# A change to a kernel

A Trainium2 kernel in raw Bass. Each change is traced through the code before it is run; then its result is given, and at the end why.

## The inputs

From the reference program:

~~~python
kernel_name = 'mk_adj_preln_d2_adj_r2_c30c23'
~~~

The reference program's inputs, by name, type and shape:

~~~text
x: float32 [8, 1024, 128]
adj: float32 [1024, 1024]
L0_gnn_W: float32 [128, 128]
L0_gnn_b_lin: float32 [128]
L0_gnn_b: float32 [128]
L1_gnn_Wc: float32 [128, 128]
L1_gnn_bc: float32 [128]
L1_gnn_g1: float32 [128]
L1_gnn_be1: float32 [128]
L1_gnn_Wq: float32 [128, 128]
L1_gnn_Wk: float32 [128, 128]
L1_gnn_Wv: float32 [128, 128]
L1_gnn_Wo: float32 [128, 128]
L1_gnn_bo: float32 [128]
L1_gnn_g2: float32 [128]
L1_gnn_be2: float32 [128]
L1_gnn_W1: float32 [128, 256]
L1_gnn_b1: float32 [256]
L1_gnn_W2: float32 [256, 128]
L1_gnn_b2: float32 [128]
L1_gnn_g3: float32 [128]
L1_gnn_be3: float32 [128]
~~~

## The kernel

This version passes the check below. Parts that the changes do not touch are left out, as marked.

~~~python
from contextlib import ExitStack
import concourse.bass as bass
from concourse import mybir
F32 = mybir.dt.float32
BF16 = mybir.dt.bfloat16
FP8 = mybir.dt.float8e4
ALU = mybir.AluOpType
ACT = mybir.ActivationFunctionType
AX = mybir.AxisListType
P = 128
B, N, D, H = 8, 1024, 128, 4
T = N // P
HALF = N // 2
HT = T // 2
HD = D // H
HID = 2 * D
HC = HID // P
EPS = 1e-5
FAR = 2.0 ** 100
# ... lines 20 to 27 stand in the diff
            if not (last and s in prep) and not (first and s in post)]
def bc(ap, n):
    return ap.rearrange("p (k o) -> p k o", o=1).to_broadcast([ap.shape[0], ap.shape[1], n])
def build(nc, x, adj, W, b_lin, b, Wc, bcv, g1, be1, Wq, Wk, Wv, Wo, bo, g2, be2, W1, b1, W2, b2, g3, be3, out):
    x1_dram = nc.dram_tensor("after_block1", (B, N, D), F32, kind="Internal").ap()
    with ExitStack() as ctx:
        sb = lambda n, s, d: ctx.enter_context(nc.sbuf_tensor(n, s, d))
        banks = ctx.enter_context(nc.psum_tensor("banks", [P, 8, HALF], F32))
        shared = {
            "ident": sb("ident", [P, P], F32),
            "neg_half": sb("neg_half", [P, T], F32),
            "adjT": sb("adjT", [P, T, N], FP8),
            "off": sb("off", [P, T, N], BF16),
            "two_over_lam": sb("two_over_lam", [P, 1], F32),
        }
        block1(nc, x, adj, W, b_lin, b, x1_dram, banks, shared)
        block2(nc, x1_dram, Wc, bcv, g1, be1, Wq, Wk, Wv, Wo, bo, g2, be2, W1, b1, W2, b2, g3, be3, out, banks, shared)
def arrivals(bt, par):
    return (bt // 2 + 1 if isinstance(bt, int) else (bt - par) // 2 + 1) * 16
# ... lines 47 to 50 left out
def block1(nc, x, adj, W, b_lin, b, x1_dram, banks, shared):
    with ExitStack() as ctx:
# ... lines 53 to 65 left out
        xin = sb("xin", [P, 2, T, D], F32)
# ... lines 67 to 78 left out
        stats = sb("stats", [P, T, 6], F32)
# ... lines 80 to 99 left out
        x_in = [sem(f"x_in{k}") for k in range(2)]
# ... lines 101 to 111 left out
        rstd_done = sem("rstd_done")
        h0_done = sem("h0_done")
# ... lines 114 to 122 left out
        thi_ready = sem("thi_ready")
        ptlo_done = sem("ptlo_done")
        pthi_done = sem("pthi_done")
        av_done = sem("av_done")
        oT_done = sem("oT_done")
        rden_done = sem("rden_done")
        y_done = sem("y_done")
        tot_done = sem("tot_done")
        v_step = sem("v_step")
        v_ready = sem("v_ready")
        fin_step = sem("fin_step")
        lam_done = sem("lam_done")
        held_pool = sem("held_pool")
        held_dve = sem("held_dve")
        held_sp = sem("held_sp")
# ... lines 138 to 145 stand in the diff
            return {u: [s for s in AUX1[u] if s in order] for u in AUX1}, order
        def base(bt):
            if isinstance(bt, int):
                return 6 if bt == 0 else 4 + PER * bt
            return bt * PER + 4
        def batches(eng, body):
            body(0, 0, 0)
            with eng.Fori(0, (B - 2) // 2) as i:
                for k in (1, 2):
                    body(i * 2 + k, k % 2, None)
            body(B - 1, (B - 1) % 2, B - 1)
        block = ctx.enter_context(nc.Block())
        @block.sync
        def _(sp):
            def hold(s, value):
                sp.wait_ge(s, value)
                sp.sem_inc(held_sp, 1)
            sp.sem_inc(x1_out, 16)
            sp.dma_start(xin[:, 0], rows(x[0])).then_inc(x_in[0], 16)
            for t in range(T):
                sp.dma_start(adj_f[:, t, :], adj[P * t:P * (t + 1), :]).then_inc(adj_in[t], 16)
            sp.dma_start(w_sb[:, :], W).then_inc(consts_in, 16)
            sp.dma_start(blin_col[:, :], b_lin.rearrange("(d o) -> d o", o=1)).then_inc(consts_in, 16)
            sp.dma_start(b_row[:, :], across(b)).then_inc(consts_in, 16)
            sp.dma_start(xin[:, 1], rows(x[1])).then_inc(x_in[1], 16)
            def body(bt, par, bk):
                if bk != 0:
                    pieces, order = lists(bk)
                    hold(aux_free, base(bt) + order.index("ot1") + 1)
                    sp.dma_start(rows(x1_dram[bt - 1] if isinstance(bt, int) else
                                      x1_dram[bass.ds(bt - 1, 1)].rearrange("o n d -> (o n) d")),
                                 xn[:, :, :]).then_inc(x1_out, 16)
            def load(bt, par):
                hold(xb_done, bt * 1)
                sp.dma_start(xin[:, 1 - par], rows(x[bt + 1] if isinstance(bt, int) else
                             x[bass.ds(bt + 1, 1)].rearrange("o n d -> (o n) d"))).then_inc(x_in[1 - par], 16)
            with sp.Fori(0, (B - 2) // 2) as i:
                for k in (1, 2):
                    load(i * 2 + k, k % 2)
                    body(i * 2 + k, k % 2, None)
            body(B - 1, (B - 1) % 2, B - 1)
            _, order = lists(B - 1)
            sp.wait_ge(aux_free, base(B - 1) + len(order) + 2)
            sp.dma_start(rows(x1_dram[B - 1]), xn[:, :, :]).then_inc(x1_out, 16)
            sp.wait_ge(x1_out, 16 * (B + 1))
        @block.gpsimd
        def _(pool):
            for m in (ident, identb, far_diag):
                nc.gpsimd.memset(m[:, :], 0.0).then_inc(zeroed, 1)
            nc.gpsimd.memset(ones[:, :], 1.0).then_inc(zeroed, 1)
            nc.gpsimd.memset(neg_half[:, :], -0.5).then_inc(zeroed, 1)
# ... lines 197 to 201 left out
            def hold(s, value):
                pool.wait_ge(s, value)
                pool.sem_inc(held_pool, 1)
            def split_v(n, m):
                if m is not None:
                    hold(v_step, n)
                nc.gpsimd.tensor_scalar(vp[:, :, 0], v[:, :], 1.0, 0.0, ALU.mult, ALU.add).then_inc(v_step, 1)
                hold(v_step, n + 1)
                nc.gpsimd.tensor_tensor(vr1[:, :], v[:, :], vp[:, :, 0], ALU.subtract).then_inc(v_step, 1)
                hold(v_step, n + 2)
                nc.gpsimd.tensor_scalar(vp[:, :, 1], vr1[:, :], 1.0, 0.0, ALU.mult, ALU.add).then_inc(v_step, 1)
                hold(v_step, n + 3)
                nc.gpsimd.tensor_tensor(vp[:, :, 2], vr1[:, :], vp[:, :, 1], ALU.subtract).then_inc(v_step, 1)
                hold(v_step, n + 4)
                pool.sem_inc(v_ready, 1)
            def ln_scale(n):
                hold(mv_done, n * 1 + 1)
                nc.gpsimd.tensor_scalar(ve[:, :], mv[:, :, 1], 1.0, EPS, ALU.mult, ALU.add).then_inc(ve_done, 1)
# ... lines 220 to 226 stand in the diff
            split_v(0, None)
# ... lines 228 to 235 stand in the diff
                if bk is None or bk > 1:
                    hold(aux_free, base(bt))
# ... lines 238 to 249 stand in the diff
                                nc.gpsimd.tensor_tensor(vsum[:, :], v[:, :], y[:, :], ALU.add).then_inc(v_step, 1)
                        if s == "norm":
# ... lines 252 to 258 stand in the diff
            act.sem_inc(oT_done, 1)
            for j in range(T):
# ... lines 261 to 269 stand in the diff
            def prep(s, value, par):
                if s in ("h0T0", "h0T1"):
                    k = int(s[-1])
                    act.wait_ge(aux_ready, value)
                    nc.scalar.activation(h0T[:, HALF * k:HALF * (k + 1)], aux, ACT.Copy).then_inc(aux_free, 1)
                if s in ("hT0", "hT1"):
                    k = int(s[-1])
                    act.wait_ge(aux_ready, value)
                    nc.scalar.activation(hT[:, par, HALF * k:HALF * (k + 1)], aux, ACT.Identity, bias=blin_col[:, 0:1])\
                        .then_inc(aux_free, 1)
                if s in ("hrow0", "hrow1"):
                    k = int(s[-1])
                    act.wait_ge(aux_ready, value)
                    nc.scalar.activation(hrow[:, par, HT * k:HT * (k + 1), :].rearrange("p t d -> p (t d)"), aux, ACT.Copy)\
# ... lines 284 to 290 stand in the diff
                act.wait_ge(max_done, U + 1)
                if not isinstance(U, int) or U >= 2:
                    act.wait_ge(thi_ready, U - 1)
                nc.scalar.activation(prob[:, u % 2, :], scores[u % 2], ACT.Exp, bias=nmax[:, u:u + 1],
                                     accum_out=den[:, par, u:u + 1]).then_inc(exp_done, 1)
            def evac_hi(ub, u):
                U = ub * T + u
                act.wait_ge(thi_ready, U + 1)
                g = u // GROUP
                if u % GROUP == 0 and (not isinstance(U, int) or U >= 2 * GROUP):
                    act.wait_ge(av_done, ub * 2 + g - 1)
                c = P * (u % GROUP)
                nc.scalar.activation(pt[:, g, HT:T, c:c + P],
                                     banks[:, BANK_T + 1, :].rearrange("p (t n) -> p t n", t=HT), ACT.Copy)\
                    .then_inc(pthi_done, 1)
            def copy_out(g, half, value):
                act.wait_ge(av_done, g + 1)
                if value is not None:
                    act.wait_ge(aux_ready, value)
                nc.scalar.activation(oT[:, HALF * half:HALF * (half + 1)], obank, ACT.Copy).then_inc(oT_done, 1)
# ... lines 311 to 319 stand in the diff
                    if bk != 0 or u >= 2:
                        evac_hi(bt if u >= 2 else bt - 1, (u - 2) % T)
                    if u == 1 and bk != 0:
                        copy_out(bt * 2 - 2, 0, base(bt))
                    if u == 5 and bk != 0:
# ... lines 325 to 330 stand in the diff
                evac_hi(B - 1, u)
            _, order = lists(B - 1)
            copy_out(2 * B - 2, 0, base(B - 1) + len(order))
            copy_out(2 * B - 1, 1, None)
        @block.vector
        def _(dve):
            def hold(s, value):
                dve.wait_ge(s, value)
                dve.sem_inc(held_dve, 1)
# ... lines 340 to 357 stand in the diff
            dve.wait_ge(sym_ready, T)
            for j in range(T):
                nc.vector.tensor_scalar(off[:, j, :], off[:, j, :], -1.0, 1.0, ALU.mult, ALU.add).then_inc(off_ready, 1)
            dve.wait_ge(off_ready, T)
            def mask_unit(U, u):
                dve.wait_ge(s_ready, U + 1)
                if not isinstance(U, int) or U >= 2:
                    hold(masked, U - 1)
                nc.vector.scalar_tensor_tensor(out=z[:, u % 2, :], in0=scores[u % 2], scalar=0.0, in1=off[:, u, :],
                                               op0=ALU.is_equal, op1=ALU.max).then_inc(z_done, 1)
            def max_unit(U, u):
                hold(masked, U + 1)
                if not isinstance(U, int) or U >= T:
                    hold(exp_done, U - T + 1)
                nc.vector.tensor_reduce(nmax[:, u:u + 1], scores[u % 2], AX.X, ALU.max, negate=True).then_inc(max_done, 1)
            def evac_lo(ub, u):
                U = ub * T + u
                hold(tlo_ready, U + 1)
                g = u // GROUP
                if u % GROUP == 0 and (not isinstance(U, int) or U >= 2 * GROUP):
                    dve.wait_ge(av_done, ub * 2 + g - 1)
                c = P * (u % GROUP)
# ... lines 380 to 394 stand in the diff
                    nc.vector.tensor_reduce(tot[:, :], aux[:, 0:T], AX.X, ALU.add).then_inc(fin_step, 1)
                    hold(fin_step, bt * 2 + 1)
                    dve.sem_inc(aux_free, 1)
                    nc.vector.tensor_scalar(tot2[:, :], tot[:, :], TINY, None, ALU.max).then_inc(fin_step, 1)
                    hold(fin_step, bt * 2 + 2)
                    nc.vector.reciprocal(rtot[:, :], tot2[:, :]).then_inc(tot_done, 1)
            def output(s, value, n, par):
                k = int(s[-1])
                if k == 0:
                    hold(exp_done, (n + 1) * T)
                    nc.vector.reciprocal(rden[:, :], den[:, par, :]).then_inc(rden_done, 1)
                    hold(rden_done, n * 1 + 1)
                    if not isinstance(n, int) or n > 0:
                        hold(x1_out, n * 16 + 16)
                hold(aux_ready, value)
                hold(xb_done, n * 1 + 1)
                for q in range(HT):
                    t = HT * k + q
                    ins = nc.vector.scalar_tensor_tensor(out=xn[:, t, :], in0=aux[:, P * q:P * (q + 1)], scalar=rden[:, t:t + 1],
                                                         in1=xb[:, par, t, :], op0=ALU.mult, op1=ALU.add)
                ins.then_inc(aux_free, 1)
# ... lines 416 to 433 stand in the diff
            for u in (T - 2, T - 1):
                evac_lo(B - 1, u)
            for k in range(2):
                output(f"ot{k}", end + k + 1, B - 1, (B - 1) % 2)
            dve.wait_ge(aux_ready, end + 3)
            nc.vector.tensor_reduce(y[:, :], aux[:, 0:3 * T].rearrange("p (t k) -> p t k", k=3), AX.X, ALU.add)\
                .then_inc(aux_free, 1)
            dve.wait_ge(aux_free, end + 3)
            nc.vector.tensor_tensor_reduce(junk[:, :], v[:, :], y[:, :], 1.0, 0.0, ALU.mult, ALU.add, nd[:, 0:1])\
                .then_inc(fin_step, 1)
            nc.vector.tensor_tensor_reduce(junk2[:, :], v[:, :], v[:, :], 1.0, 0.0, ALU.mult, ALU.add, nd[:, 1:2])\
                .then_inc(fin_step, 1)
            dve.wait_ge(aux_ready, end + 4)
            nc.vector.tensor_copy(fin[:, 0:2], aux[:, 0:2]).then_inc(fin_step, 1)
            n = 2 * B + 3
# ... lines 449 to 459 left out
            dve.wait_ge(off_ready, 2 * T)
        @block.tensor
        def _(pe):
            pe.wait_ge(idents, 3)
            for j in range(T):
                if j == 0:
                    pe.wait_ge(adj_bf, T)
                if j >= 4:
                    pe.wait_ge(adjT_copied, j - 3)
                for i in range(T):
                    ins = nc.tensor.transpose(banks[:, j % 4, :].bitcast(BF16)[:, P * i:P * (i + 1)],
                                              off[:, i, P * j:P * (j + 1)], identb[:, :])
                ins.then_inc(adjT_ready, 1)
            def prep(s, value, par, n):
                k = int(s[-1])
# ... lines 475 to 481 stand in the diff
                if s in ("hT0", "hT1"):
                    ins = nc.tensor.matmul(aux, w_sb[:, :], h0T[:, HALF * k:HALF * (k + 1)], start=True, stop=True)
                if s in ("hrow0", "hrow1"):
                    for q in range(HT):
                        t = HT * k + q
                        ins = nc.tensor.transpose(aux[:, P * q:P * (q + 1)], hT[:, par, P * t:P * (t + 1)], ident[:, :])
                ins.then_inc(aux_ready, 1)
            def power(s, value, n):
                pe.wait_ge(aux_free, value - 1)
                pe.wait_ge(v_ready, n) if s != "norm" else pe.wait_ge(v_step, n)
                if s == "norm":
                    nc.tensor.matmul(aux[:, 0:T], ones[:, :], vsum[:, :], start=True, stop=True).then_inc(aux_ready, 1)
                    return
                for j in range(T):
                    for i in range(T):
                        ins = nc.tensor.matmul(aux[:, 3 * j:3 * j + 3], sym[:, i, P * j:P * (j + 1)], vp[:, i, :],
                                               start=(i == 0), stop=(i == T - 1))
                ins.then_inc(aux_ready, 1)
# ... lines 500 to 512 left out
            def lower_unit(U, u):
                pe.wait_ge(z_done, U + 1)
                for k in range(2):
                    ins = nc.tensor.matmul(scores[u % 2][:, HALF * k:HALF * (k + 1)], far_diag[:, :],
                                           z[:, u % 2, HALF * k:HALF * (k + 1)], start=False, stop=True, skip_group_check=True)
                ins.then_inc(masked, 1)
            def transpose_unit(U, u):
                pe.wait_ge(exp_done, U + 1)
                for half, (free, ready) in enumerate(((ptlo_done, tlo_ready), (pthi_done, thi_ready))):
                    if not isinstance(U, int) or U >= 1:
                        pe.wait_ge(free, U * 1)
                    for q in range(HT):
                        t = HT * half + q
                        ins = nc.tensor.transpose(banks[:, BANK_T + half, P * q:P * (q + 1)],
                                                  prob[:, u % 2, P * t:P * (t + 1)], ident[:, :])
                    ins.then_inc(ready, 1)
            def values_chunk(g, gpar, par, c):
                if c == 0:
                    pe.wait_ge(ptlo_done, (g + 1) * GROUP)
                    pe.wait_ge(pthi_done, (g + 1) * GROUP)
                    pe.wait_ge(oT_done, g + 1)
                for j in (2 * c, 2 * c + 1):
                    ins = nc.tensor.matmul(obank, hrow[:, par, j, :], pt[:, gpar, j, :], start=(j == 0), stop=(j == T - 1))
                if c == 3:
# ... lines 537 to 543 stand in the diff
                ins.then_inc(aux_ready, 1)
            def body(bt, par, bk):
                pieces, order = lists(bk)
                U0 = bt * T
                for u in range(T):
                    if u == 0:
                        pe.wait_ge(aux_free, base(bt))
                    scores_unit(U0 + u, u, par)
                    if bk != 0 or u >= 2:
                        transpose_unit(U0 + u - 2, (u - 2) % T)
                    if u < 2 and bk != 0:
                        values_chunk(bt * 2 - 2, 0, 1 - par, u + 2)
                    if 2 <= u < 6 and bk != 0:
# ... lines 557 to 562 stand in the diff
                            prep(s, value, 1 - par, bt + 1)
# ... lines 564 to 573 stand in the diff
            for u in (T - 2, T - 1):
                transpose_unit((B - 1) * T + u, u)
            for c in (2, 3):
                values_chunk(2 * B - 2, 0, (B - 1) % 2, c)
            for c in range(4):
# ... lines 579 to 596 stand in the diff
BANKED = ("h1t0", "h1t1", "g0", "g1", "ag0", "ag1", "x1t0", "x1t1", "q0", "q1", "k0", "k1", "v0", "v1",
          "or0", "or1", "ot0", "ot1", "wo0", "wo1", "x2t0", "x2t1", "w10", "w11", "w12", "w13", "w20", "w21")
UNITS = T * H
QT = 2
QN = QT * P
QU = QT * H
AV_AT = (10, 12)
COPY_AT = 13
def block2(nc, x1_dram, Wc, bcv, g1, be1, Wq, Wk, Wv, Wo, bo, g2, be2, W1, b1, W2, b2, g3, be3, out, banks, shared):
    SCALE = float(HD) ** -0.5
    parts_dram = nc.dram_tensor("parts_of_q_and_k", (2, 3, D, N), BF16, kind="Internal").ap()
    with ExitStack() as ctx:
        sb = lambda n, s, d: ctx.enter_context(nc.sbuf_tensor(n, s, d))
        sem = lambda n: ctx.enter_context(nc.semaphore(n))
        ident, neg_half, adjT, off, two_over_lam = (shared[k] for k in ("ident", "neg_half", "adjT", "off", "two_over_lam"))
        pt = sb("pt2", [P, 2, T, H, QN], F32)
# ... lines 613 to 617 left out
        x1b = sb("x1b", [P, 2, T, D], F32)
# ... lines 619 to 628 left out
        vecs = {n: sb("v_" + n, [P, D], F32) for n in ("bc", "g1", "be1", "bo", "g2", "be2", "b2", "g3", "be3")}
# ... lines 630 to 634 left out
        for c in ("next", "last"):
            ln[c] = dict(stats=sb("stats_" + c, [P, T, 6], F32), mv=sb("mv_" + c, [P, T, 2], F32),
# ... lines 637 to 641 left out
        x_in = sem("x_in2")
# ... lines 643 to 682 left out
        oT_done = sem("oT_done2")
# ... lines 684 to 689 left out
        auxr = aux.rearrange("p (t d) -> p t d", t=HT)
# ... lines 691 to 701 left out
        PER = len(BANKED)
        PREP = [s for u in sorted(BESIDE) for half in BESIDE[u] for s in half if s not in POST2]
        POST = [s for u in sorted(BESIDE) for half in BESIDE[u] for s in half if s in POST2]
        def beside(bk):
            keep = lambda s: not (bk == 0 and s in POST2) and not (bk == B - 1 and s not in POST2)
            table = {u: [[s for s in half if keep(s)] for half in BESIDE.get(u, ([], []))] for u in range(UNITS)}
            order = [s for u in range(UNITS) for half in table[u] for s in half if s in BANKED]
            return table, order
        def base(bt):
            return PER // 2 if isinstance(bt, int) and bt == 0 else bt * PER
# ... lines 712 to 729 left out
        def _(sp):
            def hold(s, value):
                sp.wait_ge(s, value)
                sp.sem_inc(held_sp, 1)
# ... lines 734 to 740 left out
            for n, src in (("bc", bcv), ("g1", g1), ("be1", be1), ("bo", bo), ("g2", g2), ("be2", be2), ("b2", b2),
                           ("g3", g3), ("be3", be3)):
                sp.dma_start(vecs[n][:, :], across(src)).then_inc(consts_in, 16)
            def step(s, n, par):
                if s == "ln1_stats0":
                    if not isinstance(n, int) or n > 0:
                        hold(x1b_done, n * 1)
                    sp.dma_start(h1x[:, :, :], one(x1_dram, n)).then_inc(x_in, 16)
                if s in ("qstack", "kstack"):
                    k = "qk".index(s[0])
# ... lines 751 to 760 left out
            def post_step(s, n, value):
                if s == "ln3_stats0":
# ... lines 763 to 766 left out
            def body(bt, par, bk):
                table, order = beside(bk)
                for u in range(UNITS):
                    for s in table[u][0] + table[u][1]:
                        step(s, bt + 1, 1 - par) if s not in POST2 else \
                            post_step(s, bt - 1, base(bt) + order.index("w21") + 1)
            batches(sp, body)
            for s in POST:
                post_step(s, B - 1, base(B - 1) + PER)
            sp.wait_ge(out_done, 16 * (B + 1))
        @block.gpsimd
        def _(pool):
            def hold(s, value):
                pool.wait_ge(s, value)
                pool.sem_inc(held_pool, 1)
# ... lines 782 to 796 left out
            def step(s, n, par):
                if s == "ln1_stats1":
# ... lines 799 to 802 left out
                if s == "gsplit":
# ... lines 804 to 807 left out
                if s == "gmid":
# ... lines 809 to 811 left out
                if s == "lng_stats1":
                    scale("next", n, 1)
                if s == "lng_apply1":
                    hold(lng_applied, n * 1 + 1)
                    nc.gpsimd.tensor_tensor(gf, gf, rows_b("g1"), ALU.mult).then_inc(lng_affine, 1)
                    hold(lng_affine, n * 2 + 1)
                    nc.gpsimd.tensor_tensor(gf, gf, rows_b("be1"), ALU.add).then_inc(lng_affine, 1)
                if s == "x1b":
                    hold(x1_done, n * 1 + 1)
                    nc.gpsimd.tensor_tensor(x1b[:, par], h1x[:, :, :], rows_b("bo"), ALU.add).then_inc(x1b_done, 1)
                if s in ("q1", "k1"):
                    k = "qk".index(s[0])
# ... lines 824 to 829 left out
            def post_step(s, n):
                if s == "ln2_stats1":
                    scale("last", n, 0)
                if s == "ln2_apply1":
# ... lines 834 to 837 left out
                if s == "w11":
                    hold(hid_done, n * 4 + 1)
                    nc.gpsimd.tensor_tensor(post[:, :, :], post[:, :, :], rows_b("b2"), ALU.add).then_inc(x2b_done, 1)
                if s == "ln3_stats1":
                    scale("last", n, 1)
                if s == "ln3_apply1":
# ... lines 844 to 860 left out
        def _(act):
            def step(s, n, par, value):
                k = int(s[-1]) if s in BANKED else 0
                cols = slice(HALF * k, HALF * (k + 1))
                tiles = slice(HT * k, HT * (k + 1))
                if s in ("ln1_relu0", "ln1_relu1"):
                    act.wait_ge(nmr_done, n * 1 + 1)
                    L = ln["next"]
                    half = int(s[-1])
                    for t in range(HT * half, HT * (half + 1)):
# ... lines 871 to 873 left out
                if s in ("h1t0", "h1t1", "x1t0", "x1t1"):
                    act.wait_ge(aux_ready, value)
                    nc.scalar.activation(fT[:, cols], aux, ACT.Copy).then_inc(aux_free, 1)
                if s in ("g0", "g1"):
# ... lines 878 to 881 left out
                if s in ("q0", "q1", "k0", "k1"):
                    act.wait_ge(aux_ready, value)
                    nc.scalar.activation(parts[:, 3 * "qk".index(s[0]), cols], aux, ACT.Copy).then_inc(hi_done, 1)
                if s in ("v0", "v1"):
                    act.wait_ge(aux_ready, value)
                    nc.scalar.activation(vrow[:, par, tiles, :], auxr, ACT.Copy).then_inc(aux_free, 1)
            def post_step(s, n, value):
                k = int(s[-1]) if s in BANKED else 0
                if s in ("ot0", "ot1", "x2t0", "x2t1"):
                    act.wait_ge(aux_ready, value)
                    nc.scalar.activation(fT[:, HALF * k:HALF * (k + 1)], aux, ACT.Copy).then_inc(aux_free, 1)
                if s in ("w10", "w11", "w12", "w13"):
# ... lines 894 to 903 left out
                if s == "gelu":
                    act.wait_ge(hid_done, n * 4 + 4)
                    nc.scalar.activation(hidT, hidT, ACT.Gelu).then_inc(gelu_done, 1)
                if s == "res":
# ... lines 908 to 910 left out
            def exp_unit(bt, u, par):
                U = bt * UNITS + u
# ... lines 913 to 917 left out
            def evac_hi(bt, u):
# ... lines 919 to 923 left out
                nc.scalar.activation(pt[:, q % 2, HT:T, h, P * i:P * (i + 1)],
                                     banks[:, BANK_T + 1, :].rearrange("p (t n) -> p t n", t=HT), ACT.Copy)\
                    .then_inc(pthi_done, 1)
            def copy_out(bt, q, value):
# ... lines 928 to 930 left out
                nc.scalar.activation(oT[:, QN * q:QN * (q + 1)], obank, ACT.Copy).then_inc(oT_done, 1)
# ... lines 932 to 936 left out
            def body(bt, par, bk):
                table, order = beside(bk)
                def aside(half, u):
                    for s in table[u][half]:
                        value = base(bt) + order.index(s) + 1 if s in BANKED else None
                        step(s, bt + 1, 1 - par, value) if s not in POST2 else post_step(s, bt - 1, value)
                for u in range(UNITS):
# ... lines 944 to 949 left out
                    if found and not (found[1] and bk == 0):
                        q, ago = found
                        copy_out(bt - ago, q, base(bt) + order.index("or1") + 1 if q == 0 and bk != 0 else None)
# ... lines 953 to 958 left out
            value = base(B - 1) + PER // 2
# ... lines 960 to 963 left out
        def _(dve):
            def hold(s, value):
                dve.wait_ge(s, value)
                dve.sem_inc(held_dve, 1)
            dve.wait_ge(consts_in, 16 * NV)
            def statistics(c, n, k, src, half):
                L = ln[c]
                i = n * 2 + k
                for t in range(HT * half, HT * (half + 1)):
                    ins = nc.vector.bn_stats(L["stats"][:, t, :], src[:, t, :])
                if half == 0:
# ... lines 975 to 979 left out
                for t in range(T):
                    ins = nc.vector.bn_aggr(L["mv"][:, t, :], L["stats"][:, t, :])
                ins.then_inc(L["mv_done"], 1)
            def apply(c, n, k, rows_, half, done):
                L = ln[c]
                dve.wait_ge(L["rstd_done"], n * 2 + k + 1)
                for t in range(HT * half, HT * (half + 1)):
                    ins = nc.vector.tensor_scalar(rows_[:, t, :], rows_[:, t, :], L["nm"][:, t:t + 1], L["rstd"][:, t:t + 1],
                                                  ALU.add, ALU.mult)
                if half == 1:
                    ins.then_inc(done, 1)
            def step(s, n, value):
                k = int(s[-1]) if s[-1] in "01" else 0
                cols = slice(HALF * k, HALF * (k + 1))
                tiles = slice(HT * k, HT * (k + 1))
                if s in ("ln1_stats0", "ln1_stats1"):
                    dve.wait_ge(x_in, n * 16 + 16)
                    statistics("next", n, 0, h1x, k)
                if s == "gsplit":
# ... lines 999 to 1002 left out
                if s == "gmid":
                    dve.wait_ge(grem_done, n * 1 + 1)
                    nc.vector.tensor_copy(parts[:, 1, :], rem).then_inc(gmid_done, 1)
                if s in ("ag0", "ag1"):
# ... lines 1007 to 1011 left out
                if s in ("lng_stats0", "lng_stats1"):
                    dve.wait_ge(aux_free, value)
                    statistics("next", n, 1, gf, k)
                if s in ("lng_apply0", "lng_apply1"):
                    apply("next", n, 1, gf, k, lng_applied)
                if s == "lng_relu":
# ... lines 1018 to 1020 left out
                if s in ("q0", "q1", "k0", "k1"):
                    q = "qk".index(s[0])
# ... lines 1023 to 1028 left out
            def post_step(s, n, value, par):
                k = int(s[-1]) if s[-1] in "01" else 0
                tiles = slice(HT * k, HT * (k + 1))
                if s == "or0":
# ... lines 1033 to 1036 left out
                if s in ("or0", "or1"):
                    dve.wait_ge(aux_ready, value)
                    by_head = lambda a: a.rearrange("p (g d) -> p g d", d=HD)
                    nc.vector.tensor_tensor(by_head(flat(post[:, tiles, :])), by_head(aux),
                                            bc(rden[:, HT * H * k:HT * H * (k + 1)], HD), ALU.mult).then_inc(aux_free, 1)
                if s in ("wo0", "wo1"):
                    dve.wait_ge(aux_ready, value)
                    dve.wait_ge(x1b_done, n * 1 + 1)
                    nc.vector.tensor_tensor(flat(post[:, tiles, :]), aux, flat(x1b[:, par, tiles, :]), ALU.add)\
                        .then_inc(aux_free, 1)
                if s in ("ln2_stats0", "ln2_stats1"):
                    dve.wait_ge(aux_free, value)
                    statistics("last", n, 0, post, k)
                if s in ("ln2_apply0", "ln2_apply1"):
                    apply("last", n, 0, post, k, ln2_applied)
                if s in ("w20", "w21"):
# ... lines 1053 to 1056 left out
                if s in ("ln3_stats0", "ln3_stats1"):
                    dve.wait_ge(aux_free, value)
                    statistics("last", n, 1, post, k)
                if s in ("ln3_apply0", "ln3_apply1"):
                    apply("last", n, 1, post, k, ln3_applied)
            def low_unit(bt, u):
                U = bt * UNITS + u
# ... lines 1064 to 1066 left out
            def evac_lo(bt, u):
# ... lines 1068 to 1072 left out
                nc.vector.tensor_copy(pt[:, q % 2, 0:HT, h, P * i:P * (i + 1)],
                                      banks[:, BANK_T, :].rearrange("p (t n) -> p t n", t=HT)).then_inc(ptlo_done, 1)
# ... lines 1075 to 1081 left out
            def body(bt, par, bk):
                table, order = beside(bk)
                seen = [base(bt)]
                def aside(half, u):
                    for s in table[u][half]:
                        if s in BANKED:
                            seen[0] = base(bt) + order.index(s) + 1
# ... lines 1089 to 1099 left out
            value = base(B - 1) + PER // 2
# ... lines 1101 to 1104 left out
        def _(pe):
            pe.wait_ge(consts_in, 16 * NV)
            def turn(src, k, nodes_in_rows):
                for q in range(HT):
                    t = HT * k + q
# ... lines 1110 to 1112 left out
            def times(w, k):
                for q in range(HT):
                    t = HT * k + q
# ... lines 1116 to 1120 left out
            def convolve(t):
                q = t % HT
# ... lines 1123 to 1127 left out
            def step(s, n, par, value):
                k = int(s[-1]) if s in BANKED else 0
                if s in BANKED and s not in ("ag0", "ag1"):
                    bank_free(value)
                if s in ("ag0a", "ag1a"):
                    bank_free(value + 1)
                    if s == "ag0a":
# ... lines 1135 to 1137 left out
                    for t in (HT * k, HT * k + 1):
                        convolve(t)
                if s in ("ag0", "ag1"):
                    for t in (HT * k + 2, HT * k + 3):
                        ins = convolve(t)
                if s in ("h1t0", "h1t1"):
# ... lines 1144 to 1146 left out
                if s in ("g0", "g1"):
                    ins = times(wts["c"][:, :], k)
                if s in ("x1t0", "x1t1"):
# ... lines 1150 to 1152 left out
                if s in ("q0", "q1", "k0", "k1"):
                    ins = nc.tensor.matmul(aux, wts[s[0]][:, :], fT[:, HALF * k:HALF * (k + 1)], start=True, stop=True)
                if s in ("v0", "v1"):
# ... lines 1156 to 1158 left out
            def post_step(s, n, value):
# ... lines 1160 to 1163 left out
                if s in ("or0", "or1"):
                    if k == 0:
                        pe.wait_ge(oT_done, (n + 1) * (T // QT))
                    ins = turn(oT, k, False)
                if s in ("ot0", "ot1"):
                    ins = turn(post, k, True)
                if s in ("wo0", "wo1"):
                    ins = times(wts["o"][:, :], k)
                if s in ("x2t0", "x2t1"):
# ... lines 1173 to 1175 left out
                if s in ("w10", "w11", "w12", "w13"):
                    c, half = k // 2, k % 2
                    ins = nc.tensor.matmul(aux, w1_sb[:, P * c:P * (c + 1)], fT[:, HALF * half:HALF * (half + 1)],
                                           start=True, stop=True)
                if s in ("w20", "w21"):
                    if k == 0:
                        pe.wait_ge(gelu_done, n * 1 + 1)
                    for q in range(HT):
                        t = HT * k + q
# ... lines 1185 to 1188 left out
            def scores_unit(bt, u, par):
                U = bt * UNITS + u
# ... lines 1191 to 1198 left out
            def transpose_unit(bt, u):
                U = bt * UNITS + u
                pe.wait_ge(exp_done, U + 1)
                for half, (free, ready) in enumerate(((ptlo_done, tlo_ready), (pthi_done, thi_ready))):
                    if not isinstance(U, int) or U >= 1:
                        pe.wait_ge(free, U * 1)
                    for q in range(HT):
                        t = HT * half + q
                        ins = nc.tensor.transpose(banks[:, BANK_T + half, P * q:P * (q + 1)],
                                                  prob[:, u % 2, P * t:P * (t + 1)], ident[:, :])
                    ins.then_inc(ready, 1)
            def values_half(bt, q, par, half):
                g = bt * (T // QT) + q
                if half == 0:
                    pe.wait_ge(ptlo_done, bt * UNITS + (q + 1) * QU)
                    pe.wait_ge(pthi_done, bt * UNITS + (q + 1) * QU)
                    if not isinstance(g, int) or g >= 1:
                        pe.wait_ge(oT_done, g * 1)
                for j in range(HT * half, HT * (half + 1)):
# ... lines 1218 to 1221 left out
                if half == 1:
# ... lines 1223 to 1228 left out
            def body(bt, par, bk):
                table, order = beside(bk)
                def aside(half, u):
                    for s in table[u][half]:
                        if s in BANKED or s in ("ag0a", "ag1a"):
                            value = base(bt) + order.index(s) + 1 if s in BANKED else base(bt) + order.index(s[:3])
                            step(s, bt + 1, 1 - par, value) if s not in POST2 else post_step(s, bt - 1, value)
                for u in range(UNITS):
# ... lines 1237 to 1243 left out
                    for half, at in enumerate(AV_AT):
                        found = quarters(u, at)
                        if found and not (found[1] and bk == 0):
                            q, ago = found
                            values_half(bt - ago, q, par if ago == 0 else 1 - par, half)
# ... lines 1249 to 1252 left out
            for half in range(2):
                values_half(B - 1, T // QT - 1, (B - 1) % 2, half)
            value = base(B - 1) + PER // 2
# ... lines 1256 to 1276 left out
~~~

## The check

Each version is built for the chip and then run in the instruction-level simulator with its race detector on. The run must end, and the outputs must be finite and agree with the reference within bounds. A version can fail by a data race, a semaphore race, a deadlock, NaN or inf, wrong values, a read of memory that it has not written, or a refusal by the build. The simulator fills memory that was never written with NaN and refuses most reads of bytes that still belong to an earlier tile.

## Change 1, to the kernel above

~~~diff
--- before.py
+++ after.py
@@ -20,8 +20,10 @@
 TINY = 1e-30
 GROUP = 4
 BANK_T, BANK_O, BANK_AUX = 4, 6, 7
-AUX1 = {0: ["pw0"], 1: ["pw1"], 2: ["h0T0"], 3: ["h0T1", "pw2"], 4: ["hT0"], 5: ["hT1", "norm"],
-        6: ["hrow0", "ot0"], 7: ["hrow1", "ot1"]}
+AUX1 = {0: ["pw0"], 1: [], 2: ["ot0"], 3: ["pw1", "h0T0"], 4: ["h0T1", "hT0"], 5: ["hT1", "norm"],
+        6: ["hrow0", "ot1"], 7: ["hrow1"]}
+LN_AT = (0, 1)
+RELU_AT = (2, 3)
 PREP1 = ["h0T0", "h0T1", "hT0", "hT1", "hrow0", "hrow1"]
 def aux_list(table, first, last, prep, post):
     return [s for u in sorted(table) for s in table[u]
@@ -138,8 +140,9 @@
         aux = banks[:, BANK_AUX, :]
         obank = banks[:, BANK_O, :]
         scores = [banks[:, 2 * k:2 * k + 2, :].rearrange("p a n -> p (a n)") for k in range(2)]
-        PER = 12
-        VSTEPS = 16
+        PER = 11
+        PW = 2
+        VSTEPS = 5 * PW + 1
         def lists(bk):
             first, last = bk is not None and bk == 0, bk is not None and bk == B - 1
             order = aux_list(AUX1, first, last, PREP1, ("ot0", "ot1"))
@@ -220,7 +223,7 @@
                 nc.gpsimd.tensor_scalar(nm[:, :], mv[:, :, 0], -1.0, 0.0, ALU.mult, ALU.add).then_inc(ve_done, 1)
                 hold(ve_done, n * 2 + 2)
                 if not isinstance(n, int) or n > 0:
-                    hold(h0_done, n * 1)
+                    hold(h0_done, n * 2)
                 nc.gpsimd.tensor_tensor(rstd[:, :], ve[:, :], neg_half[:, :], ALU.pow).then_inc(rstd_done, 1)
                 hold(rstd_done, n * 2 + 1)
                 nc.gpsimd.tensor_tensor(nmr[:, :], nm[:, :], rstd[:, :], ALU.mult).then_inc(rstd_done, 1)
@@ -228,8 +231,6 @@
             ln_scale(0)
             def body(bt, par, bk):
                 pieces, order = lists(bk)
-                if bk != B - 1:
-                    ln_scale(bt + 1)
                 if bk == 0:
                     hold(consts_in, 48)
                 hold(x_in[par], arrivals(bt, par))
@@ -238,12 +239,14 @@
                 nc.gpsimd.tensor_tensor(xb[:, par], xin[:, par], b_row[:, :].rearrange("p (o d) -> p o d", o=1)
                                         .to_broadcast([P, T, D]), ALU.add).then_inc(xb_done, 1)
                 for u in range(T):
+                    if u == LN_AT[1] and bk != B - 1:
+                        ln_scale(bt + 1)
                     for s in pieces[u]:
                         k = 4 + bt * VSTEPS
-                        if s in ("pw0", "pw1", "pw2"):
+                        if s in ("pw0", "pw1"):
                             n = int(s[2])
-                            hold(y_done, bt * 3 + n + 1)
-                            if n < 2:
+                            hold(y_done, bt * PW + n + 1)
+                            if n < PW - 1:
                                 nc.gpsimd.tensor_tensor(v[:, :], v[:, :], y[:, :], ALU.add).then_inc(v_step, 1)
                                 split_v(k + 5 * n + 1, 0)
                             else:
@@ -252,7 +255,7 @@
                             hold(tot_done, bt * 1 + 1)
                             nc.gpsimd.tensor_tensor(v[:, :], vsum[:, :], rtot[:, 0:1].to_broadcast([P, T]), ALU.mult)\
                                 .then_inc(v_step, 1)
-                            split_v(k + 12, 0)
+                            split_v(k + 5 * (PW - 1) + 2, 0)
             batches(pool, body)
         @block.scalar
         def _(act):
@@ -261,9 +264,9 @@
                 act.wait_ge(adjT_ready, j + 1)
                 nc.scalar.activation(adjT[:, j, :], banks[:, j % 4, :].bitcast(BF16), ACT.Copy, saturate=False)\
                     .then_inc(adjT_copied, 1)
-            def normalize(n, par):
+            def normalize(n, par, half):
                 act.wait_ge(rstd_done, n * 2 + 2)
-                for t in range(T):
+                for t in range(HT * half, HT * (half + 1)):
                     ins = nc.scalar.activation(h0[:, t, :], xin[:, par, t, :],
                                                ACT.Relu, bias=nmr[:, t:t + 1], scale=rstd[:, t:t + 1])
                 ins.then_inc(h0_done, 1)
@@ -284,7 +287,8 @@
                         .then_inc(aux_free, 1)
             act.wait_ge(consts_in, 48)
             act.wait_ge(x_in[0], 16)
-            normalize(0, 0)
+            for half in range(2):
+                normalize(0, 0, half)
             for n, s in enumerate(PREP1):
                 prep(s, n + 1, 0)
             def exp_unit(U, u, par):
@@ -311,9 +315,6 @@
             def body(bt, par, bk):
                 pieces, order = lists(bk)
                 U0 = bt * T
-                if bk != B - 1:
-                    act.wait_ge(x_in[1 - par], arrivals(bt + 1, 1 - par))
-                    normalize(bt + 1, 1 - par)
                 for u in range(T):
                     if bk != 0 or u >= 1:
                         exp_unit(U0 + u - 1, (u - 1) % T, par if u >= 1 else 1 - par)
@@ -325,6 +326,9 @@
                         copy_out(bt * 2 - 1, 1, None)
                     for s in pieces[u]:
                         prep(s, base(bt) + order.index(s) + 1, 1 - par)
+                    if u in RELU_AT and bk != B - 1:
+                        act.wait_ge(x_in[1 - par], arrivals(bt + 1, 1 - par))
+                        normalize(bt + 1, 1 - par, RELU_AT.index(u))
             batches(act, body)
             exp_unit(B * T - 1, T - 1, (B - 1) % 2)
             for u in (T - 2, T - 1):
@@ -340,18 +344,21 @@
             for t in range(T):
                 dve.wait_ge(adj_in[t], 16)
                 nc.vector.tensor_copy(off[:, t, :], adj_f[:, t, :]).then_inc(adj_bf, 1)
-            def ln_stats(n, par):
+            def ln_stats(n, par, half):
                 hold(x_in[par], arrivals(n, par))
+                for t in range(HT * half, HT * (half + 1)):
+                    ins = nc.vector.bn_stats(stats[:, t, :], xin[:, par, t, :])
+                if half == 0:
+                    return
                 if not isinstance(n, int) or n > 0:
                     hold(rstd_done, n * 2)
-                for t in range(T):
-                    ins = nc.vector.bn_stats(stats[:, t, :], xin[:, par, t, :])
                 ins.then_inc(stats_done, 1)
                 hold(stats_done, n * 1 + 1)
                 for t in range(T):
                     ins = nc.vector.bn_aggr(mv[:, t, :], stats[:, t, :])
                 ins.then_inc(mv_done, 1)
-            ln_stats(0, 0)
+            for half in range(2):
+                ln_stats(0, 0, half)
             for j in range(T):
                 dve.wait_ge(adjT_copied, j + 1)
                 nc.vector.tensor_tensor(sym[:, j, :], off[:, j, :], adjT[:, j, :], ALU.add).then_inc(sym_ready, 1)
@@ -380,15 +387,12 @@
                 nc.vector.tensor_copy(pt[:, g, 0:HT, c:c + P],
                                       banks[:, BANK_T, :].rearrange("p (t n) -> p t n", t=HT)).then_inc(ptlo_done, 1)
             def power(s, value, bt):
-                if s in ("pw0", "pw1", "pw2"):
+                if s in ("pw0", "pw1"):
                     hold(aux_ready, value)
-                    if int(s[2]) == 0:
-                        hold(v_ready, bt * 3 + 1)
-                    else:
-                        hold(v_ready, bt * 3 + 1 + int(s[2]))
+                    hold(v_ready, bt * PW + 1 + int(s[2]))
                     nc.vector.tensor_reduce(y[:, :], aux[:, 0:3 * T].rearrange("p (t k) -> p t k", k=3), AX.X, ALU.add)\
                         .then_inc(y_done, 1)
-                    hold(y_done, bt * 3 + int(s[2]) + 1)
+                    hold(y_done, bt * PW + int(s[2]) + 1)
                     dve.sem_inc(aux_free, 1)
                 if s == "norm":
                     hold(aux_ready, value)
@@ -416,18 +420,18 @@
             def body(bt, par, bk):
                 pieces, order = lists(bk)
                 U0 = bt * T
-                if bk != B - 1:
-                    ln_stats(bt + 1, 1 - par)
                 for u in range(T):
                     mask_unit(U0 + u, u)
                     if bk != 0 or u >= 2:
                         evac_lo(bt if u >= 2 else bt - 1, (u - 2) % T)
+                    max_unit(U0 + u, u)
                     for s in pieces[u]:
                         value = base(bt) + order.index(s) + 1
                         power(s, value, bt)
                         if s in ("ot0", "ot1"):
                             output(s, value, bt - 1, 1 - par)
-                    max_unit(U0 + u, u)
+                    if u in LN_AT and bk != B - 1:
+                        ln_stats(bt + 1, 1 - par, LN_AT.index(u))
             batches(dve, body)
             _, order = lists(B - 1)
             end = base(B - 1) + len(order)
@@ -475,7 +479,7 @@
                 if not isinstance(value, int) or value > 1:
                     pe.wait_ge(aux_free, value - 1)
                 if s == "h0T0":
-                    pe.wait_ge(h0_done, n * 1 + 1)
+                    pe.wait_ge(h0_done, n * 2 + 2)
                 if s in ("h0T0", "h0T1"):
                     for q in range(HT):
                         ins = nc.tensor.transpose(aux[:, P * q:P * (q + 1)], h0[:, HT * k + q, :], ident[:, :])
@@ -537,7 +541,7 @@
                     ins.then_inc(av_done, 1)
             def output(k, value, n):
                 pe.wait_ge(aux_free, value - 1)
-                pe.wait_ge(oT_done, (n + 1) * 2 + 1)
+                pe.wait_ge(oT_done, n * 2 + 2 + k)
                 for q in range(HT):
                     t = HT * k + q
                     ins = nc.tensor.transpose(aux[:, P * q:P * (q + 1)], oT[:, P * t:P * (t + 1)], ident[:, :])
@@ -557,6 +561,7 @@
                         values_chunk(bt * 2 - 1, 1, 1 - par, u - 2)
                     if u >= 6:
                         values_chunk(bt * 2, 0, par, u - 6)
+                    lower_unit(U0 + u, u)
                     for s in pieces[u]:
                         value = base(bt) + order.index(s) + 1
                         if s in PREP1:
@@ -564,10 +569,9 @@
                         elif s in ("ot0", "ot1"):
                             output(int(s[-1]), value, bt - 1)
                         elif s == "norm":
-                            power(s, value, bt * VSTEPS + 4 + 11)
+                            power(s, value, bt * VSTEPS + 4 + 5 * (PW - 1) + 1)
                         else:
-                            power(s, value, bt * 3 + 1 + int(s[2]))
-                    lower_unit(U0 + u, u)
+                            power(s, value, bt * PW + 1 + int(s[2]))
             batches(pe, body)
             _, order = lists(B - 1)
             end = base(B - 1) + len(order)
@@ -579,18 +583,18 @@
                 values_chunk(2 * B - 1, 1, (B - 1) % 2, c)
             for k in range(2):
                 output(k, end + k + 1, B - 1)
-            power("last", end + 3, B * 3 + 1)
+            power("last", end + 3, B * PW + 1)
             pe.wait_ge(aux_free, end + 3)
             pe.wait_ge(fin_step, 2 * B + 2)
             nc.tensor.matmul(aux[:, 0:2], ones[:, :], nd[:, :], start=True, stop=True).then_inc(aux_ready, 1)
 BESIDE = {
-    0: ([], ["ln1_stats0"]), 1: ([], ["ln1_stats1"]), 2: ([], ["ln1_relu0"]), 3: ([], ["ln1_relu1", "h1t0"]), 4: ([], ["h1t1"]),
-    5: (["g0"], ["g1"]), 6: (["or0"], ["or1", "gsplit"]), 7: (["ot0"], ["ot1"]), 8: (["wo0"], ["wo1", "gmid"]),
-    9: ([], ["ln2_stats0"]), 10: ([], ["ag0a", "ln2_stats1"]), 11: (["ag0"], ["lng_stats0"]), 12: ([], ["ln2_apply0"]),
-    13: (["ag1a"], ["ln2_apply1"]), 14: (["ag1"], ["lng_stats1"]), 15: ([], ["lng_apply0"]), 16: ([], ["lng_apply1"]),
-    18: ([], ["lng_relu"]), 19: (["x1t0"], ["x1t1"]), 20: ([], ["q0"]), 21: (["q1"], ["k0", "qstack"]),
-    22: (["k1"], ["v0", "kstack"]), 23: (["v1"], ["x2t0", "x1b"]), 24: (["x2t1"], ["w10"]), 25: (["w11", "w12"], ["w13", "gelu"]),
-    27: (["w20"], ["w21", "ln3_stats0"]), 28: ([], ["ln3_stats1"]), 29: (["ln3_apply0"], ["ln3_apply1"]), 31: ([], ["res"]),
+    0: ([], ["ln1_stats0"]), 1: ([], ["ln1_stats1"]), 2: ([], ["ln1_relu0"]), 3: ([], ["ln1_relu1"]), 4: ([], ["h1t0"]),
+    5: (["h1t1"], ["g0"]), 6: (["g1"], ["or0", "gsplit"]), 7: (["or1"], ["ot0"]), 8: (["ot1"], ["wo0", "gmid"]),
+    9: (["wo1"], ["ln2_stats0"]), 10: ([], ["ln2_stats1"]), 11: (["ag0a"], []), 12: (["ag0"], ["ln2_apply0"]),
+    13: (["ag1a"], ["ln2_apply1"]), 14: (["ag1"], ["lng_stats0"]), 15: ([], ["lng_stats1"]), 17: ([], ["lng_apply0"]), 18: ([], ["lng_apply1"]),
+    20: ([], ["lng_relu"]), 21: (["x1t0"], ["x1t1"]), 22: (["q0"], ["q1", "qstack"]), 23: (["v0"], ["v1"]),
+    24: (["k0"], ["k1", "kstack", "x1b"]), 25: ([], ["x2t0"]), 26: (["x2t1"], ["w10"]), 27: (["w11"], ["w12"]), 28: (["w13"], ["gelu"]),
+    29: ([], ["w20"]), 30: (["w21"], ["ln3_stats0", "ln3_stats1"]), 31: (["ln3_apply0"], ["ln3_apply1", "res"]),
 }
 POST2 = ("or0", "or1", "ot0", "ot1", "wo0", "wo1", "ln2_stats0", "ln2_stats1", "ln2_apply0", "ln2_apply1", "x2t0", "x2t1",
          "w10", "w11", "w12", "w13", "gelu", "w20", "w21", "ln3_stats0", "ln3_stats1", "ln3_apply0", "ln3_apply1", "res")
~~~

### Trace

1. Hunks in order.
- Line 20: new `AUX1` slots, with `LN_AT = (0, 1)` and `RELU_AT = (2, 3)`.
- Line 138: `PER` 11, `PW` 2, `VSTEPS` 11; these scale `aux_ready`, `aux_free` and `v_step`.
- Line 220: `ln_scale` holds `h0_done` at `n * 2`.
- Lines 228 and 238: Pool's `ln_scale(bt + 1)` moves from the top of the body to u=1, after the `xb` add; `y_done` and `v_step` are renumbered.
- Line 252: the `split_v` count after the norm.
- Lines 261, 284, 311, 325: ACT's `normalize` is split in halves, `h0_done` rises by 2 per batch, and it moves to the end of u=2 and u=3.
- Lines 340, 380, 416: DVE `ln_stats` in halves after the pieces of u=0 and u=1; `max_unit` precedes the pieces; power counts use `PW`.
- Lines 475, 537, 557, 579: PE `h0_done` and `oT_done` waits, `lower_unit` before the pieces, `PW` counts; also a new `BESIDE` table.

2. Bank-turn counts. `AUX1` holds pw0, ot0, pw1, h0T0, h0T1, hT0, hT1, norm, hrow0, ot1, hrow1, which is 11. Batch 0 drops ot0 and ot1, leaving 9, and `base(0)` = 6, so 6 + 9 = 15 = `base(1)`. Batch 7 has `base` 81 and five pieces, so `end` = 86. The numbering agrees.

3. Power counts. The first split leaves `v_step` 4. In a batch pw0 adds 1+4, pw1 adds 1 for `vsum`, and norm adds 1+4, which is 11. With k = 4 + 11·bt, the split after pw0 starts at k+1, `vsum` ends at k+6, and the scaled v ends at k+7. The code passes `k + 5 * n + 1`, PE's `5 * (PW - 1) + 1` = 6, and `5 * (PW - 1) + 2` = 7. `v_ready` gains 2 per batch, so pw0 and pw1 wait for 2·bt+1 and 2·bt+2, and the last product waits for 17. These match. Sixteen shifted products replace twenty-four; whether that is accurate enough depends on the adjacency's spectrum, which is not printed.

4. Attention output. ACT starts `oT_done` at 1 and copy g brings it to g+2. For g = 2n+k, PE's `n * 2 + 2 + k` is exactly that. ot0 sits at u=2, after the copy at u=1; ot1 sits at u=6, after the copy at u=5. The numbers and places close.

5. Statistics buffers. Half 0 of `bn_stats` now writes `stats` without `hold(rstd_done, n * 2)`. Could the previous `bn_aggr` still read it? DVE held `aux_ready` for the previous norm, which PE raised after h0T0, hence after `h0_done`, `rstd_done` and `mv_done`. For n=1, the scores of batch 0 need hT, which descends from the same chain. `mv` is still written after the hold. No fault here.

6. `xin` reuse, since the move of `ln_scale` took a wait away from before the `xb` add. SP's `load(bt, par)` does `hold(xb_done, bt * 1)` and overwrites `xin[:, 1 - par]`, which held x[bt-1]. Its readers are DVE's stats, Pool's `xb` add and ACT's `normalize(bt-1)`. What orders the last of these before the DMA?
- Before the change, Pool's body(0) ran `ln_scale(1)` first, with `hold(h0_done, 1)`, so `xb_done` = 1 implied that normalize(0) had finished.
- Now body(0) runs `hold(consts_in, 48)`, `hold(x_in[par], ...)`, skips `hold(aux_free, ...)` because `bk` is 0, and issues the `xb` add. Before it came `split_v(0, None)` and `ln_scale(0)`, which for n=0 skips the `h0_done` hold and ends by raising `rstd_done` to 2.

7. Following it with numbers. At `rstd_done` = 2 two paths become free. ACT, after eight adjT copies and its waits, reads `xin[:, 0, t, :]` in eight activations. Pool adds `xin[:, 0]` and raises `xb_done` to 1. SP's first loop trip, load(1, 1), then passes and starts x[2] into `xin[:, 0]`. SP's printed preamble has no wait at all, and no semaphore raised by ACT lies between. The DMA write and the reads of `normalize(0, 0, half)` are unordered. The Trainium skill's overview says engines have their own instruction streams and synchronise only through semaphores, so this is a data race on SBUF.

8. A middle load: load(2) waits `xb_done` 2. Before that add Pool ran body(0)'s norm, which held `tot_done`, after PE's norm, after h0T0's wait on both halves of normalize(1). That path orders the later loads, so the exposed trip is the first.

9. ACT's new order at u=3. The loop runs `prep(s, ...)` for pieces[3] = pw1, h0T0, and only afterwards `normalize(bt + 1, 1 - par, 1)`. In batch 0 h0T0 has index 2, so ACT waits `aux_ready` >= 6+2+1 = 9. PE has given 6 in the prologue, then pw0 and pw1, which is 8. For the ninth, PE runs `pe.wait_ge(h0_done, n * 2 + 2)` with n=1, i.e. 4. The prologue gave 2 and u=2's half gives 3; the fourth comes from the normalize that stands behind ACT's own wait. ACT waits on PE and PE on ACT, on every schedule: a deadlock in body 0.

10. Which comes first? normalize(0) precedes ACT's prologue preps and all of body 0. The x[2] DMA needs only `xb_done` = 1, which does not depend on ACT's u=3. Both racing accesses therefore occur before the point where ACT stops, and a detector working as the run proceeds meets the unordered pair first.

11. `BESIDE`. All 28 banked names are still there, with 14 in the preparation set, so `base(0)` = 14 agrees. k now follows v, qstack follows q1, ag0a precedes ag0, w13 precedes gelu, and w21 precedes the ln3 steps. Several bodies that would close each reuse are left out. It is reached only after block 1.

12. Weighing: two faults stand. The `xin[:, 0]` overwrite is unordered with normalize(0) on any schedule and lies earlier in the run. The circular wait between ACT and PE at u=3 of batch 0 is certain too, but later. The forecast is a failure, reported as a data race on `xin`; if that pair went unreported, the run would hang.

Verdict before the run: it fails with a data race (chance of passing: 2 in 100).

### Result

The version failed with a data race.

~~~text
RaceCondition: Single-core race (core 0)
WRITE(xin) without proper synchronization with prior op READ(xin) which is Activation instruction #9, but this WRITE is only synchronized with Activation instructions through #0. The current op is SDMA packets on HWDGE queue of SP (qSPDynamicHW) engines 0,1,2,3,4,5,6,7,8,9,10,11,12,13,14,15 (#13 on engine 0).
Prior Instruction I-493 : ACT Activation wait:S[rstd_done]>=2 out=[dt.float32@h0_set:[[1024, 128], [1, 128]]] in=[dt.float32@xin_set:[[2048, 128], [1, 128]], dt.float32@nmr_set:[[8, 128], [1, 1]], dt.float32@rstd_set:[[8, 128], [1, 1]], 0] func=ActivationFunctionType.Relu 
Current Instruction I-83 :  SP DMACopy out=[dt.float32@xin_set:[[2048, 128], [128, 8], [1, 128]], R64[SP_bcreg0_lo:SP_bcreg0_hi]] in=[dt.float32@in_x_set:R[SP_tmp_81][[128, 128], [16384, 8], [1, 128]], R64[SP_bcreg0_lo:SP_bcreg0_hi]] queue=qSPDynamicHW mode=Copy oob_is_err=True cce_op=AluOpType.bypass single_packet=False ant_dge_precooked=True  update:S[x_in0]+=16
  Fi
~~~

## Trying a fix

Steps 6 and 7: SP's `DMACopy` I-83 writes `xin` unordered with `normalize`'s read I-493, which waits `rstd_done` >= 2. `load` must also hold `h0_done` at `bt * 2`. Step 9's circular wait needs the second half of `normalize` ahead of ACT's `prep("h0T0")`.

~~~diff
--- before.py
+++ after.py
@@ -181,4 +181,5 @@
             def load(bt, par):
                 hold(xb_done, bt * 1)
+                hold(h0_done, bt * 2)
                 sp.dma_start(xin[:, 1 - par], rows(x[bt + 1] if isinstance(bt, int) else
                              x[bass.ds(bt + 1, 1)].rearrange("o n d -> (o n) d"))).then_inc(x_in[1 - par], 16)
@@ -325,9 +326,9 @@
                     if u == 5 and bk != 0:
                         copy_out(bt * 2 - 1, 1, None)
-                    for s in pieces[u]:
-                        prep(s, base(bt) + order.index(s) + 1, 1 - par)
                     if u in RELU_AT and bk != B - 1:
                         act.wait_ge(x_in[1 - par], arrivals(bt + 1, 1 - par))
                         normalize(bt + 1, 1 - par, RELU_AT.index(u))
+                    for s in pieces[u]:
+                        prep(s, base(bt) + order.index(s) + 1, 1 - par)
             batches(act, body)
             exp_unit(B * T - 1, T - 1, (B - 1) % 2)
~~~

`load(bt)` replaces x[bt-1], whose two halves bring `h0_done` to 2·bt, in the prologue or body bt-2, so the wait closes no cycle. At u=3 ACT now raises `h0_done` to 2·bt+4 before it waits for h0T0, which PE can then issue. The main risks left are the accuracy of sixteen shifted products and the new `BESIDE` slots in bodies that are left out. A pass is more likely than not. Chance of passing: 72 in 100.

The patched version passed the check.

The check passed, so neither the race nor the circular wait remains; sixteen products are accurate enough for the test's inputs. It proves neither hunk alone, and the patched version was not run on a chip. The patch cures both faults and keeps the change's slots. It gives up only the unsafe overlap of `load` with `normalize`. Pool could instead hold `h0_done` before the `xb` add, which would order that add after `normalize` as well; that form was not run.

## Why change 1 failed

One rule decides the reported race, and a second the deadlock that stood behind it. Engines run separate streams and are ordered only by semaphores, as the Trainium skill's overview says. Before the change Pool's `hold(h0_done, n * 1)` inside `ln_scale(1)` stood ahead of the `xb` add, so `xb_done` also carried ACT's reads.

The second rule is that an engine must not wait for something that depends on its own later instruction; before the change `normalize` stood ahead of every `prep` in the body.

A chip has no other ordering for the `xin` pair either, so x[2] could replace x[0] under a late ACT; the actual timing is not run.

The trace in hindsight. The verdict before the run was right, and by the true cause. Steps 6 and 7 decided it. Step 7 is loose in one place: Pool does not need `rstd_done` at 2 for its add, since its last printed hold on it is `hold(rstd_done, n * 2 + 1)`, and the add follows in program order. The pair stays unordered all the same. The race was reported first, as step 10 forecast. Its "therefore" is too strong, though: ACT's stop comes after the `xb` add, but no wait puts the x[2] DMA itself ahead of that stop.

Step 9's deadlock recounts: value 6+2+1 = 9, PE wants `h0_done` 4, and ACT stands at 3. The run of change 1 stopped before it, so the deadlock itself was never observed.

Step 3 left the accuracy of sixteen products open; the patched version's check settles that for the test's inputs. Step 11 rested partly on left-out bodies; the patched version passed with the same `BESIDE`.

To carry over. When a block that contains waits moves later on one engine, list which semaphores raised after its old place carried those waits to other engines. Here a DMA that reuses a buffer relied on `xb_done` to stand for ACT's reads too.
